# A change to a kernel

A Trainium2 kernel in raw Bass. Each change is traced through the code before it is run; then its result is given, and at the end why.

## The inputs

The reference program's inputs, by name, type and shape:

~~~text
x: float32 [4, 512, 128]
cond_1024: float32 [4, 128]
ctx_1024: float32 [4, 77, 128]
mask_BxS2_bf1: bool [4, 77]
mask_SxS_bk0: bool [512, 512]
L0_xcond_adaLN_W: float32 [128, 1152]
L0_xcond_adaLN_b: float32 [1152]
L0_xcond_norm1_w: float32 [128]
L0_xcond_qkv_W: float32 [128, 384]
L0_xcond_attn_out_W: float32 [128, 128]
L0_xcond_normc_w: float32 [128]
L0_xcond_cq_W: float32 [128, 128]
L0_xcond_ck_W: float32 [128, 128]
L0_xcond_cv_W: float32 [128, 128]
L0_xcond_co_W: float32 [128, 128]
L0_xcond_norm2_w: float32 [128]
L0_xcond_mlp_W1: float32 [128, 512]
L0_xcond_mlp_b1: float32 [512]
L0_xcond_mlp_W2: float32 [512, 128]
L0_xcond_mlp_b2: float32 [128]
L1_xcond_w_ada: float32 [128, 1152]
L1_xcond_b_ada: float32 [1152]
L1_xcond_w_qkv: float32 [128, 384]
L1_xcond_b_qkv: float32 [384]
L1_xcond_w_so: float32 [128, 128]
L1_xcond_b_so: float32 [128]
L1_xcond_w_q: float32 [128, 128]
L1_xcond_b_q: float32 [128]
L1_xcond_w_kv: float32 [128, 256]
L1_xcond_b_kv: float32 [256]
L1_xcond_w_co: float32 [128, 128]
L1_xcond_b_co: float32 [128]
L1_xcond_w_m1: float32 [128, 1024]
L1_xcond_b_m1: float32 [1024]
L1_xcond_w_m2: float32 [512, 128]
L1_xcond_b_m2: float32 [128]
L2_xcond_Wq: float32 [128, 128]
L2_xcond_bq: float32 [128]
L2_xcond_Wkv: float32 [128, 256]
L2_xcond_bkv: float32 [256]
L2_xcond_Wp: float32 [128, 128]
L2_xcond_bp: float32 [128]
L2_xcond_Wss_q: float32 [128, 256]
L2_xcond_bss_q: float32 [256]
L2_xcond_Wss_kv: float32 [128, 256]
L2_xcond_bss_kv: float32 [256]
L3_xcond_ada_w: float32 [128, 768]
L3_xcond_ada_b: float32 [768]
L3_xcond_qkv_w: float32 [128, 384]
L3_xcond_qkv_b: float32 [384]
L3_xcond_self_o_w: float32 [128, 128]
L3_xcond_self_o_b: float32 [128]
L3_xcond_norm2_g: float32 [128]
L3_xcond_norm2_b: float32 [128]
L3_xcond_q_w: float32 [128, 128]
L3_xcond_q_b: float32 [128]
L3_xcond_kv_w: float32 [128, 256]
L3_xcond_kv_b: float32 [256]
L3_xcond_cross_o_w: float32 [128, 128]
L3_xcond_cross_o_b: float32 [128]
L3_xcond_mlp_w1: float32 [128, 512]
L3_xcond_mlp_b1: float32 [512]
L3_xcond_mlp_w2: float32 [512, 128]
L3_xcond_mlp_b2: float32 [128]
~~~

## The kernel

This version passes the check below. Parts that the changes do not touch are left out, as marked.

~~~python
import numpy as np
import concourse.bass as bass
from concourse import mybir
from contextlib import ExitStack
f32, bf16, u8 = mybir.dt.float32, mybir.dt.bfloat16, mybir.dt.uint8
ALU, ACT, AX = mybir.AluOpType, mybir.ActivationFunctionType, mybir.AxisListType
B, L, C, H, D, LC = 4, 512, 128, 16, 8, 77
PT = 128
NT = L // PT
G = 4
ITEMS = B * (H // G)
COMBOS = 6
KR = D * COMBOS
MASK0 = KR
MAX0, MAXES = 64, 3 * 4
SCALE = float(np.float32(1.0) / np.sqrt(np.float32(D)))
NEG = -float(2 ** 100)
LOW = -3.0e38
SHIFT = 32
WIN = 64
ADA = [("L0_xcond_adaLN_W", 9), ("L1_xcond_w_ada", 9), ("L2_xcond_Wss_q", 2), ("L2_xcond_Wss_kv", 2),
       ("L3_xcond_ada_w", 6)]
WTS = [("L0_xcond_qkv_W", 3), ("L0_xcond_attn_out_W", 1), ("L0_xcond_cq_W", 1), ("L0_xcond_ck_W", 1),
# ... lines 24 to 29 left out
VECS = [("L0_xcond_adaLN_b", 9), ("L0_xcond_norm1_w", 1), ("L0_xcond_normc_w", 1), ("L0_xcond_norm2_w", 1),
# ... lines 31 to 35 left out
GATES = [("L0_xcond_adaLN_b", 2), ("L0_xcond_adaLN_b", 5), ("L0_xcond_adaLN_b", 8), ("L1_xcond_b_ada", 2),
         ("L1_xcond_b_ada", 5), ("L1_xcond_b_ada", 8), ("L3_xcond_ada_b", 2), ("L3_xcond_ada_b", 5)]
ROWS = [("L0_xcond_mlp_b2", 0), ("L1_xcond_b_qkv", 2), ("L1_xcond_b_so", 0), ("L1_xcond_b_kv", 1),
# ... lines 39 to 41 left out
def starts(table):
    at, n = {}, 0
    for name, k in table:
        at[name] = n
        n += k
    return at, n
ADA_AT, N_ADA = starts(ADA)
WTS_AT, N_WTS = starts(WTS)
VEC_AT, N_VEC = starts(VECS)
N_W0 = WTS_AT["L1_xcond_w_qkv"]
PHASES = [
    dict(ln=0, proj=("L0_xcond_qkv_W", None), kv=True, att=0, rope=True),
    dict(ln=1, post=("L0_xcond_attn_out_W", None, 0), proj=("L0_xcond_cq_W", None), att=1),
    dict(ln=2, post=("L0_xcond_co_W", None, 1),
         mlp=("L0_xcond_mlp_W1", "L0_xcond_mlp_b1", "L0_xcond_mlp_W2", "L0_xcond_mlp_b2", 2, False)),
    dict(ln=3, proj=("L1_xcond_w_qkv", "L1_xcond_b_qkv"), kv=True, att=2, roll=True),
    dict(ln=4, post=("L1_xcond_w_so", "L1_xcond_b_so", 3), proj=("L1_xcond_w_q", "L1_xcond_b_q"), att=3),
    dict(ln=5, post=("L1_xcond_w_co", "L1_xcond_b_co", 4),
         mlp=("L1_xcond_w_m1", "L1_xcond_b_m1", "L1_xcond_w_m2", "L1_xcond_b_m2", 5, True)),
    dict(ln=6, proj=("L2_xcond_Wq", "L2_xcond_bq"), att=4),
    dict(ln=7, post=("L2_xcond_Wp", "L2_xcond_bp", None), proj=("L3_xcond_qkv_w", "L3_xcond_qkv_b"), kv=True,
         att=5),
    dict(ln=8, post=("L3_xcond_self_o_w", "L3_xcond_self_o_b", 6), proj=("L3_xcond_q_w", "L3_xcond_q_b"),
         att=6),
    dict(ln=9, post=("L3_xcond_cross_o_w", "L3_xcond_cross_o_b", None),
         mlp=("L3_xcond_mlp_w1", "L3_xcond_mlp_b1", "L3_xcond_mlp_w2", "L3_xcond_mlp_b2", 7, False)),
]
EPS = [1e-5, 1e-5, 1e-5, 1e-6, 1e-6, 1e-6, 1e-5, 1e-6, 1e-6, 1e-6]
LN_KV = 10
SELF, WINDOW, CROSS = "self", "window", "cross"
ATTS = [dict(kind=SELF, mask=True), dict(kind=CROSS, kc=0, mask=True), dict(kind=WINDOW),
        dict(kind=CROSS, kc=1, topk=True), dict(kind=CROSS, kc=2), dict(kind=SELF), dict(kind=CROSS, kc=3)]
CONTEXT = [("L0_xcond_ck_W", 0, "L0_xcond_cv_W", 0, None, None),
# ... lines 75 to 77 left out
BIAS = 64
# ... lines 79 to 95 left out
def with_(key):
    return [p for p, ph in enumerate(PHASES) if ph.get(key)]
STEP = {"ln": list(range(len(PHASES))), "post": with_("post"), "q": with_("proj"), "kv": with_("kv"),
        "mlp": with_("mlp")}
def nth(step, p, s):
    return B * STEP[step].index(p) + s + 1
def mlp_chunks(p):
    return 2 * NT if PHASES[p]["mlp"][5] else NT
def nth_chunk(p, s, c):
    return sum(B * mlp_chunks(x) for x in STEP["mlp"] if x < p) + s * mlp_chunks(p) + c + 1
def joined(p):
    if not PHASES[p].get("post"):
        return 0
    return 2 if ATTS[PHASES[p - 1]["att"]]["kind"] == SELF else 1
def parts_written(p, s):
    return sum(16 * (6 if PHASES[x].get("kv") else 3) for x in STEP["q"] if x <= p)
def build(nc, x, ctx_in, mask_kv, mask_ss, ada, wts, vecs, bias_rows, rope, ident_in, side_in, out):
    stack = ExitStack()
    with stack:
        def sb(name, shape, dt=f32):
            return stack.enter_context(nc.sbuf_tensor(name, shape, dt))
        def sem(name):
            return stack.enter_context(nc.semaphore(name))
        q_scr = nc.dram_tensor("q_scr", (B, C, COMBOS, L), bf16, kind="Internal").ap()
        k_scr = nc.dram_tensor("k_scr", (B, C, COMBOS, L), bf16, kind="Internal").ap()
        c_scr = nc.dram_tensor("c_scr", (len(CONTEXT), C, COMBOS, B * LC), bf16, kind="Internal").ap()
# ... lines 122 to 124 left out
        X = sb("X", [PT, B, NT, C])
        W = sb("W", [C, N_WTS, C])
        COL = sb("COL", [C, N_VEC])
        BROW = sb("BROW", [1, len(ROWS), C])
        ONES = sb("ONES", [PT, PT])
        GCOL = sb("GCOL", [C, len(GATES), B])
        GATE = sb("GATE", [PT, len(GATES), B, C])
        SCSH = sb("SCSH", [C, 2, 11, B])
        IDF = sb("IDF", [PT, PT])
        IDB = sb("IDB", [PT, PT], bf16)
        IDNEG = sb("IDNEG", [PT, PT], bf16)
        SIDE = sb("SIDE", [4, L], bf16)
        SELM = sb("SELM", [PT, G, PT], bf16)
        MROW = sb("MROW", [2, B, LC], bf16)
        WROT = sb("WROT", [C, 2, C])
        QS = sb("QS", [PT, 4, G, L], bf16)
        KS = sb("KS", [PT, 4, G, L], bf16)
        ZERO = sb("ZERO", [MAXES, L], bf16)
        P = sb("P", [PT, 2, G, L])
        UT = P
        V = sb("V", [PT, B, NT, H, D + 1])
        VC = sb("VC", [LC, len(CONTEXT), B, H, D + 1])
        VG = sb("VG", [PT, 4, NT, G, 32])
        OTS = sb("OTS", [PT, 2, L])
        ON = sb("ON", [PT, B, NT, C])
        SHARE = sb("SHARE", [PT, 6144], bf16)
        COS = SHARE[:, 0:1024].bitcast(f32)
        SIN = SHARE[:, 1024:2048].bitcast(f32)
        MASKN = SHARE[:, 2048:4096].rearrange("p (t k) -> p t k", t=NT)
        MASKT = SHARE[:, 4096:6144].rearrange("p (t k) -> p t k", t=NT)
        REST = SHARE[:, 0:4 * NT * G * LC].rearrange("p (u t h k) -> p u t h k", u=4, t=NT, h=G)
        XN = sb("XN", [PT, 2, NT, C])
        HT = sb("HT", [C, 2, L + SHIFT])
        OT_ = sb("OT_", [C, 2, L])
        TMP = sb("TMP", [PT, NT, C])
        RA = sb("RA", [C, 2, L])
        PARTS = sb("PARTS", [C, 2, 2, 3, L], bf16)
        V8 = sb("V8", [PT, 4, NT, G, 8])
        V8B = sb("V8B", [PT, 2, G, 8])
        TK = sb("TK", [PT, NT, G, LC])
        JUNK = sb("JUNK", [PT, 2, L], bf16)
        MRES = sb("MRES", [PT, 2, NT, G])
        MP = sb("MP", [PT, 4, NT, G, 3], bf16)
        MTS = sb("MTS", [PT, 4, L], bf16)
        OWN = MTS[0:MAXES, :, :].rearrange("p a b -> p (a b)")
        RC = sb("RC", [PT, 2, NT, G])
        STAT = sb("STAT", [PT, NT, 6])
        MV = sb("MV", [PT, NT, 2])
        VE = sb("VE", [PT, NT])
        RSTD = sb("RSTD", [PT, 3, NT])
        HALF = sb("HALF", [PT, NT])
        COND = sb("COND", [C, 3, B])
        PF = P[:, :, :, :].rearrange("p a b c -> p (a b c)")
        ADAW = PF[:, 0:N_WTS * 0 + 28 * C].rearrange("p (n c) -> p n c", c=C)
        CTX = OTS[0:LC, 0, :].rearrange("p (b c) -> p b c", b=B)
        CTN = OTS[0:LC, 1, :].rearrange("p (b c) -> p b c", b=B)
        TKF = TK[:, :, :, :].rearrange("p a b c -> p (a b c)")
        CXT, CZT, CREST = (TKF[:, i * B * LC:(i + 1) * B * LC] for i in range(3))
        DIAG = ON[:, 0:2, :, :]
        VROW = XN[:, 0, 0, :]
        MSKU = ON[:, 2, :, :].rearrange("p a b -> p (a b)").bitcast(u8).rearrange("p (t k) -> p t k", t=NT)
        MKU = TKF[0:2, 3 * B * LC:4 * B * LC].bitcast(u8)[:, 0:B * LC]
        SIDE32 = PF[0:4, 28 * C:28 * C + L]
        CPARTS = [t.rearrange("p a b -> p (a b)").bitcast(bf16)[:, 0:3 * B * LC].rearrange("p (s k) -> p s k", s=3)
                  for t in (JUNK[:, :, :], ON[:, 3, :, :])]
        bank = [stack.enter_context(nc.psum_tensor(f"bank{i}", [PT, 512], f32)) for i in range(2)]
        ST = [stack.enter_context(nc.psum_tensor(f"scoresT{i}", [PT, 2, 512], f32)) for i in range(2)]
        b6 = stack.enter_context(nc.psum_tensor("bank6", [PT, 512], f32))
        b7 = stack.enter_context(nc.psum_tensor("bank7", [PT, 512], f32))
# ... lines 194 to 201 left out
        dve_step, pool_step = sem("dve_step"), sem("pool_step")
        on_turned, ot_ready, out_done, post_added = (sem(n) for n in ("on_turned", "ot_ready", "out_done", "post_added"))
        stats_ready, rstd_ready, xn_ready, xn_turned, h_ready = (
            sem(n) for n in ("stats_ready", "rstd_ready", "xn_ready", "xn_turned", "h_ready"))
        proj_q, proj_k, proj_v, v_ready = (sem(n) for n in ("proj_q", "proj_k", "proj_v", "v_ready"))
        q_roped = sem("q_roped")
# ... lines 208 to 225 left out
        def wt(name, chunk=0):
            return W[:, WTS_AT[name] + chunk, :]
        def col(name, chunk=0):
            i = VEC_AT[name] + chunk
            return COL[:, i:i + 1]
        def brow(name, chunk=0):
            return BROW[0:1, ROWS.index((name, chunk)), :]
        def w_ready(eng, name):
            eng.wait_ge(ld_w0 if WTS_AT[name] < N_W0 else ld_w1, 16)
        def items(eng, body):
            with eng.Fori(0, B - 1) as it:
                for u in range(G):
                    body(it, u, False)
            for u in range(G):
                body(B - 1, u, True)
# ... lines 241 to 260 left out
        def att_of(p):
            return PHASES[p - 1].get("att") if p else None
        block = stack.enter_context(nc.Block())
        @block.sync
        def _(sp):
# ... lines 266 to 280 left out
            RUNS = {0: [(0, 3, None), (3, 2, None), (5, 1, None)],
                    1: [(0, 3, 0), (3, 2, 1), (5, 1, 2)]}
            def write_parts(dst, parts, side, done):
                for first, n, one in RUNS[side]:
                    src = parts[:, 0:n] if one is None else parts[:, one:one + 1].broadcast_to(
                        [C, n] + list(parts.shape[2:]))
                    sp.dma_start(dst[:, first:first + n], src).then_inc(done, 16)
            def context_parts(l):
                sp.wait_ge(set_dve, DVE[f"part3_{l}"])
                for first, n, one in RUNS[1]:
                    sp.dma_start(c_scr[l, :, first:first + n, :],
                                 CPARTS[l % 2][:, one:one + 1].broadcast_to([C, n, B * LC])
                                 ).then_inc(ctx_k_dma[l], 16)
            def phase(p):
                ph = PHASES[p]
                if not ph.get("proj"):
                    return
                for s in range(B):
                    if s == B - 1:
                        first_loads(ATTS[ph["att"]], p)
                    for side in range(2 if ph.get("kv") else 1):
                        sp.wait_ge(part3[side], nth("kv" if side else "q", p, s))
                        write_parts((k_scr if side else q_scr)[s], PARTS[:, s % 2, side], side, scratch_written[s])
                    if p == 0 and s:
                        context_parts(s - 1)
# ... lines 306 to 339 left out
            def attention(a, p):
                for s in range(1, B):
                    sp.wait_ge(scratch_written[s], parts_written(p, s))
                ahead = a["LA"] - 1
                def max_to_q(it, u):
                    it, u = (it, u) if u < G else (it + 1, u - G)
                    sp.wait_ge(max_copied, it * G + (a["item0"] + u + 1))
                    sp.dma_start(QS[MAX0:MAX0 + MAXES, u, :, :],
                                 MTS[0:MAXES, u:u + 1, :].broadcast_to([MAXES, G, L])).then_inc(max_rows[u], 16)
                def step(it, u, last):
                    more = not (last and u + ahead >= G)
                    if a["kind"] == SELF and more:
                        max_to_q(it, u + ahead)
                    if not last:
                        sp.wait_ge(t_scored, it * (2 * G * a["KT"]) + (a["t0"] + 2 * a["KT"] * (u + 1)))
                        load(a, it + 1, u)
                if a["kind"] == SELF:
                    max_to_q(0, 0)
                if a["k"] == 0:
                    context_parts(3)
                items(sp, step)
# ... lines 361 to 370 left out
        def _(pe):
# ... lines 372 to 376 left out
            def modulation(first, chunks):
                for n in chunks:
                    raw = n < ADA_AT["L1_xcond_w_ada"]
                    mm = pe.matmul(bk[0 if first else 1][:, n * B:n * B + B], ADAW[:, n, :],
                                   COND[:, 0 if raw else 2, :], start=True, stop=True)
                mm.then_inc(set_pe, 1)
            modulation(True, range(2))
            def gate(n):
                pe.wait_ge(set_dve, DVE[f"diag{n}"])
                pe.matmul(bk[n % 2], ONES[:, :], DIAG[:, n % 2, :, :].rearrange("p a b -> p (a b)"),
                          start=True, stop=True).then_inc(set_pe, 1)
# ... lines 388 to 396 left out
            def turn_context(src):
                for b in range(B):
                    mm = pe.transpose(bk[0][:, b * LC:b * LC + LC], src[:, b, :], IDF[0:LC, 0:LC])
                mm.then_inc(set_pe, 1)
# ... lines 401 to 412 left out
            def free(dve_step, act_step):
                if dve_step:
                    pe.wait_ge(set_dve, DVE[dve_step])
                if act_step:
                    pe.wait_ge(set_act, ACTS[act_step])
            def extra(s):
                if s == 1:
                    pe.wait_ge(consts, CONSTS["ONES"])
                    modulation(False, range(2, N_ADA))
                elif s == 2:
                    pe.wait_ge(ld_ctx, 16)
                    free("scales", None)
                    turn_context(CTX)
                    context(0)
                    free("rest_0", "v_0")
                    gate(0)
                    gate(1)
                elif s == 3:
                    pe.wait_ge(ld_brow, 16)
                    free("rest_0", "gate1")
                    turn_masks()
                    free(None, "mask3")
                    gate(2)
                    gate(3)
                    free(None, "gate3")
                    context(1)
                elif s == 4:
                    free("rest_1", "v_1")
                    gate(4)
                    gate(5)
                    free("ctxn", "gate5")
                    turn_context(CTN)
                    context(2)
                elif s == 5:
                    free("rest_2", "v_2")
                    gate(6)
                    gate(7)
                    free(None, "gate7")
                    context(3)
            def entry(p):
                k = att_of(p)
                if k is not None:
                    att_over(pe, k, m_reduced)
# ... lines 456 to 474 left out
            def turn_xn(p, s):
                pe.wait_ge(xn_ready, nth("ln", p, s))
                if s >= 1:
                    pe.wait_ge(h_ready, nth("ln", p, s - 1))
# ... lines 479 to 482 left out
                for t in range(NT):
                    mm = pe.transpose(bk[2][:, t * PT:t * PT + PT], XN[:, s % 2, t, :], IDF[:, :])
                mm.then_inc(xn_turned, 1)
            def project(p, s):
                ph = PHASES[p]
# ... lines 488 to 550 left out
            def phase(p):
                is_mlp = "mlp" in PHASES[p]
                for s in range(B + 2):
                    joins = "post" in PHASES[p] and joined(p) <= s < B
                    if joins:
                        turn_on(p, s)
                    if s >= 2:
                        (up if is_mlp else project)(p, s - 2)
                    if joins:
                        project_out(p, s)
                    if 1 <= s <= B:
                        turn_xn(p, s - 1)
                    if s >= 2 and is_mlp:
                        down(p, s - 2)
                    if p == 0:
                        extra(s)
# ... lines 567 to 662 left out
                def b7_free(it, u, maxes, outs):
                    pe.wait_ge(max_copied, it * G + (a["item0"] + u + maxes))
                    pe.wait_ge(o_normed, it * G + (a["item0"] + u + outs))
# ... lines 666 to 675 left out
                        def t(pr):
                            if kt + 1 < KT:
                                t_scores(it, u, kt + 1, pr)
                            elif left > 1:
                                t_scores(it, u + 1, 0, pr)
# ... lines 681 to 736 left out
        def _(act):
            ACT_ID, ACT_EXP = ACT.Identity, ACT.Exp
# ... lines 739 to 757 left out
            def part2_of(l):
                act.wait_ge(set_dve, DVE[f"rest_{l}"])
                act.activation(CPARTS[l % 2][:, 1], CREST, ACT.Copy).then_inc(set_act, 1)
            def gate(n):
                act.wait_ge(set_pe, PES[f"gate{n}"])
                act.activation(GATE[:, n, :, :], bk[n % 2].rearrange("p (b c) -> p b c", b=B), ACT.Copy
                               ).then_inc(set_act, 1)
            def extra(s):
                if s == 2:
                    act.wait_ge(set_pe, PES["cxt"])
                    act.activation(CXT, bk[0][:, 0:B * LC], ACT.Copy).then_inc(set_act, 1)
                    part1_and_v(0)
                    gate(0)
                    gate(1)
                elif s == 3:
                    part2_of(0)
                    for kt in range(NT):
                        act.wait_ge(set_pe, PES[f"mask{kt}"])
                        act.activation(MASKT[:, kt, :], bk[kt % 2].bitcast(bf16)[:, 0:L], ACT.Copy
                                       ).then_inc(set_act, 1)
                    gate(2)
                    gate(3)
                    part1_and_v(1)
                elif s == 4:
                    part2_of(1)
                    gate(4)
                    gate(5)
                    act.wait_ge(set_pe, PES["czt"])
                    act.wait_ge(set_dve, DVE["scales"])
                    for b in range(B):
                        i = act.activation(CZT[:, b * LC:b * LC + LC], bk[0][:, b * LC:b * LC + LC], ACT_ID,
                                           scale=SCSH[:, 0, LN_KV, b:b + 1], bias=SCSH[:, 1, LN_KV, b:b + 1])
                    i.then_inc(set_act, 1)
                    part1_and_v(2)
                elif s == 5:
                    part2_of(2)
                    gate(6)
                    gate(7)
                    part1_and_v(3)
                    part2_of(3)
            def post(p, s):
                act.wait_ge(on_turned, nth("post", p, s))
                if s >= 2:
                    act.wait_ge(out_done, nth("post", p, s - 2))
                if PHASES[p - 1].get("roll"):
                    act.activation(OT_[:, s % 2, SHIFT:L], bk[0][:, 0:L - SHIFT], ACT.Copy)
                    act.activation(OT_[:, s % 2, 0:SHIFT], bk[0][:, L - SHIFT:L], ACT.Copy).then_inc(ot_ready, 1)
                else:
                    act.activation(OT_[:, s % 2, :], bk[0], ACT.Copy).then_inc(ot_ready, 1)
            def scaled(p, s):
                ln = PHASES[p]["ln"]
                sc, sh = SCSH[:, 0, ln, s:s + 1], SCSH[:, 1, ln, s:s + 1]
                act.wait_ge(xn_turned, nth("ln", p, s))
                if p == 0:
                    act.wait_ge(set_dve, DVE["scale0"])
                if p or s >= 2:
                    h_last_read(act, *((p, s - 2) if s >= 2 else (p - 1, s + 2)))
                if PHASES[p].get("roll"):
# ... lines 816 to 851 left out
            def phase(p):
                for s in range(B + 2):
                    if "post" in PHASES[p] and joined(p) <= s < B:
                        post(p, s)
                    if s >= 2:
                        (mlp if "mlp" in PHASES[p] else first_parts)(p, s - 2)
                    if 1 <= s <= B:
                        scaled(p, s - 1)
                    if p == 0:
                        extra(s)
            def attention(a, p):
                KT, KP, LA, kind = a["KT"], a["KP"], a["LA"], a["kind"]
                act.preload_act_table(ACT_EXP)
                def exps(it, u, kt):
                    n = KT * u + kt
                    for pr in range(2):
                        act.wait_ge(t_scored, it * (2 * G * KT) + (a["t0"] + 2 * n + pr + 1))
                        act.wait_ge(pv_done, it * (G * KT) + (a["u0"] + n - 1))
                        act.activation(P[0:KP, n % 2, 2 * pr:2 * pr + 2, :], ST[pr][0:KP, :, :], ACT_EXP, scale=SCALE
                                       ).then_inc(exp_done, 1)
                def copy_max(it, u):
                    it, u = (it, u) if u < G else (it + 1, u - G)
                    act.wait_ge(max_turned, it * G + (a["item0"] + u + 1))
                    act.wait_ge(t_scored, it * (2 * G * KT) + (a["t0"] + 2 * KT * (u - 3)))
                    act.activation(MTS[0:MAXES, u, :], b7[:, :].bitcast(bf16)[0:3 * G, 0:L], ACT.Copy
                                   ).then_inc(max_copied, 1)
                def copy_out(it, u):
                    act.wait_ge(pv_done, it * (G * KT) + (a["u0"] + KT * (u + 1)))
                    act.wait_ge(o_turned, it * G + (a["item0"] + u - 1))
                    act.activation(OTS[:, u % 2, :], b6[:, :], ACT.Copy).then_inc(ot_copied, 1)
                def item(it, u, last, first=False):
                    left = G - u if last else 2 * G
                    for kt in range(KT):
                        exps(it, u, kt)
                        if kt == 0 and not first:
                            copy_out(it, u - 1)
                        if kt == (2 if first and kind == SELF else 0) and left > LA - 1:
                            copy_max(it, u + LA - 1)
                        if last and u == G - 1 and kt < joined(p + 1):
                            post(p + 1, kt)
                for u in range(LA - 1):
                    copy_max(0, u)
                for u in range(G):
                    item(0, u, False, first=(u == 0))
                with act.Fori(1, B - 1) as it:
                    for u in range(G):
                        item(it, u, False)
                for u in range(G):
                    item(B - 1, u, True)
                copy_out(B - 1, G - 1)
            for p in range(len(PHASES)):
                phase(p)
                if "att" in PHASES[p]:
                    attention(ATTS[PHASES[p]["att"]], p)
        @block.vector
        def _(dve):
            steps = [0]
            def link(i):
                steps[0] += 1
                i.then_inc(dve_step, 1)
                dve.wait_ge(dve_step, steps[0])
            for s in (m_reduced, o_inverted, o_normed, top_found, top_read):
                dve.sem_inc(s, BIAS)
            cond = COL[:, VEC_AT["cond_1024"]:VEC_AT["cond_1024"] + B]
            dve.wait_ge(ld_id, 16)
            dve.tensor_copy(IDB[:, :], IDF[:, :])
            dve.tensor_scalar(IDNEG[:, :], IDF[:, :], NEG, None, ALU.mult)
            dve.wait_ge(set_act, 2)
            dve.tensor_copy(COND[:, 0, :], cond)
            link(dve.tensor_scalar(COND[:, 1, :], COND[:, 1, :], 1.0, None, ALU.add))
            link(dve.reciprocal(COND[:, 1, :], COND[:, 1, :]))
            dve.tensor_tensor(COND[:, 2, :], cond, COND[:, 1, :], ALU.mult).then_inc(set_dve, 1)
            mod0, mod = (bk[i][:, 0:128].rearrange("p (n b) -> p n b", b=B) for i in range(2))
            def put(kind, ln, ada_name, chunk, bias_name, plus=0.0):
                src = mod0 if ada_name == "L0_xcond_adaLN_W" and chunk < 2 else mod
                return dve.tensor_scalar(SCSH[:, kind, ln, :], src[:, ADA_AT[ada_name] + chunk, :],
                                         col(bias_name, chunk), plus, ALU.add, ALU.add)
            def layer0_scale(j, w):
                put(1, j, "L0_xcond_adaLN_W", 3 * j, "L0_xcond_adaLN_b")
                link(put(0, j, "L0_xcond_adaLN_W", 3 * j + 1, "L0_xcond_adaLN_b", 1.0))
                return dve.tensor_scalar(SCSH[:, 0, j, :], SCSH[:, 0, j, :], col(w), None, ALU.mult)
            def scales():
                dve.wait_ge(set_pe, PES["mod"])
                for n, (bias_name, chunk) in enumerate(GATES):
                    ada_name = {"L0_xcond_adaLN_b": "L0_xcond_adaLN_W", "L1_xcond_b_ada": "L1_xcond_w_ada",
                                "L3_xcond_ada_b": "L3_xcond_ada_w"}[bias_name]
                    dve.tensor_scalar(GCOL[:, n, :], mod[:, ADA_AT[ada_name] + chunk, :], col(bias_name, chunk),
                                      None, ALU.add)
                for j, w in enumerate(("L0_xcond_normc_w", "L0_xcond_norm2_w")):
                    layer0_scale(1 + j, w)
                for j in range(3):
                    put(1, 3 + j, "L1_xcond_w_ada", 3 * j, "L1_xcond_b_ada")
                    put(0, 3 + j, "L1_xcond_w_ada", 3 * j + 1, "L1_xcond_b_ada", 1.0)
                for ln, ada_name, bias_name in ((6, "L2_xcond_Wss_q", "L2_xcond_bss_q"),
                                                (LN_KV, "L2_xcond_Wss_kv", "L2_xcond_bss_kv")):
                    put(0, ln, ada_name, 0, bias_name, 1.0)
                    put(1, ln, ada_name, 1, bias_name)
                for ln, chunk in ((7, 0), (9, 3)):
                    put(1, ln, "L3_xcond_ada_w", chunk, "L3_xcond_ada_b")
                    put(0, ln, "L3_xcond_ada_w", chunk + 1, "L3_xcond_ada_b", 1.0)
                dve.tensor_copy(SCSH[:, 0, 8, :], col("L3_xcond_norm2_g").broadcast_to([C, B]))
                dve.tensor_copy(SCSH[:, 1, 8, :], col("L3_xcond_norm2_b").broadcast_to([C, B])
                                ).then_inc(set_dve, 1)
                dve.wait_ge(set_dve, DVE["scales"])
            def diag(n):
                if n >= 2:
                    dve.wait_ge(set_pe, PES[f"gate{n - 2}"])
                dve.tensor_tensor(DIAG[:, n % 2, :, :], IDF[:, None, :].broadcast_to([C, B, C]),
                                  GCOL[:, n, :][:, :, None].broadcast_to([C, B, C]), ALU.mult
                                  ).then_inc(set_dve, 1)
            def rotated_weights():
                dve.wait_ge(ld_w0, 16)
                for i in range(2):
                    w = wt("L0_xcond_qkv_W", i).rearrange("p (h d) -> p h d", d=D)
                    r = WROT[:, i, :].rearrange("p (h d) -> p h d", d=D)
                    dve.tensor_scalar(r[:, :, 0:D // 2], w[:, :, D // 2:D], -1.0, None, ALU.mult)
                    last = dve.tensor_copy(r[:, :, D // 2:D], w[:, :, 0:D // 2])
                last.then_inc(set_dve, 1)
            def masks():
                dve.wait_ge(ld_side, 16)
                dve.tensor_copy(SIDE[:, :], SIDE32)
                dve.wait_ge(ld_mask, 32)
                dve.tensor_scalar(MROW[:, :, :].rearrange("p b k -> p (b k)"), MKU, -NEG, NEG, ALU.mult,
                                  ALU.add)
                dve.tensor_scalar(MASKN, MSKU, -NEG, NEG, ALU.mult, ALU.add).then_inc(set_dve, 1)
            def normalise_context():
                dve.wait_ge(ld_ctx, 16)
                for b in range(B):
                    i = dve.bn_stats(STAT[0:LC, b, :], CTX[:, b, :])
                link(i)
                for b in range(B):
                    i = dve.bn_aggr(MV[0:LC, b, :], STAT[0:LC, b, :])
                i.then_inc(set_dve, 1)
                dve.wait_ge(set_dve, DVE["cstat"])
                dve.wait_ge(set_pool, 1)
                for b in range(B):
                    i = dve.tensor_scalar(CTN[:, b, :], CTX[:, b, :], MV[0:LC, b, 0:1], RSTD[0:LC, 2, b:b + 1],
                                          ALU.subtract, ALU.mult)
                i.then_inc(set_dve, 1)
                dve.wait_ge(set_dve, DVE["ctxn"])
            def rest_of(l):
                kb = CONTEXT[l][4]
                dve.wait_ge(set_act, ACTS[f"part1_{l}"])
                if kb:
                    i = dve.scalar_tensor_tensor(out=CREST, in0=bk[0][:, 0:B * LC], scalar=col(kb),
                                                 in1=CPARTS[l % 2][:, 0], op0=ALU.add, op1=ALU.subtract)
                else:
                    i = dve.tensor_tensor(CREST, bk[0][:, 0:B * LC], CPARTS[l % 2][:, 0], ALU.subtract)
                i.then_inc(set_dve, 1)
            def part3_of(l):
                dve.wait_ge(set_act, ACTS[f"part2_{l}"])
                dve.wait_ge(set_dve, DVE[f"rest_{l}"])
                dve.tensor_tensor(CPARTS[l % 2][:, 2], CREST, CPARTS[l % 2][:, 1], ALU.subtract
                                  ).then_inc(set_dve, 1)
                dve.wait_ge(set_dve, DVE[f"part3_{l}"])
            def extra(s):
                if s == 0:
                    dve.wait_ge(set_pe, PES["mod0"])
                    layer0_scale(0, "L0_xcond_norm1_w").then_inc(set_dve, 1)
                    rotated_weights()
                elif s == 1:
                    masks()
                    dve.memset(VG[:, :, :, :, :], 0.0)
                    scales()
                elif s == 2:
                    diag(0)
                    diag(1)
                    rest_of(0)
                    diag(2)
                    diag(3)
                elif s == 3:
                    part3_of(0)
                    rest_of(1)
                    normalise_context()
                    diag(4)
                    diag(5)
                elif s == 4:
                    part3_of(1)
                    rest_of(2)
                    diag(6)
                    diag(7)
                elif s == 5:
                    part3_of(2)
                    rest_of(3)
                    part3_of(3)
            def post(p, s):
                gate = PHASES[p]["post"][2]
                dve.wait_ge(out_done, nth("post", p, s))
                ps = bk[1].rearrange("p (t c) -> p t c", t=NT)
                if gate is None:
                    dve.tensor_tensor(X[:, s, :, :], ps, X[:, s, :, :], ALU.add).then_inc(post_added, 1)
                else:
                    link(dve.tensor_tensor(TMP[:, :, :], ps,
                                           GATE[:, gate, s, :][:, None, :].broadcast_to([PT, NT, C]), ALU.mult))
                    dve.tensor_tensor(X[:, s, :, :], TMP[:, :, :], X[:, s, :, :], ALU.add).then_inc(post_added, 1)
                dve.wait_ge(post_added, nth("post", p, s))
            def stats(p, s):
                if p == 0:
                    dve.wait_ge(ld_x[s], 16)
                if p or s:
                    dve.wait_ge(xn_ready, nth("ln", p, s) - 1)
                    dve.wait_ge(rstd_ready, nth("ln", p, s) - 1)
                for t in range(NT):
                    i = dve.bn_stats(STAT[:, t, :], X[:, s, t, :])
                link(i)
                for t in range(NT):
                    i = dve.bn_aggr(MV[:, t, :], STAT[:, t, :])
                i.then_inc(stats_ready, 1)
            def normalise(p, s):
                dve.wait_ge(rstd_ready, nth("ln", p, s))
                if p or s >= 2:
                    dve.wait_ge(xn_turned, nth("ln", p, s) - 2)
                dve.wait_ge(stats_ready, nth("ln", p, s))
                for t in range(NT):
                    i = dve.tensor_scalar(XN[:, s % 2, t, :], X[:, s, t, :], MV[:, t, 0:1], RSTD[:, s % 2, t:t + 1],
                                          ALU.subtract, ALU.mult)
                i.then_inc(xn_ready, 1)
            def join(p, s):
                if "post" in PHASES[p]:
                    post(p, s)
                stats(p, s)
                normalise(p, s)
            def rests(p, s):
                ph = PHASES[p]
                bias = ph["proj"][1]
                sides = range(2 if ph.get("kv") else 1)
                if ph.get("rope"):
                    dve.wait_ge(ld_rope, 16)
                    for side in sides:
                        dve.wait_ge((proj_q, proj_k)[side], s + 1)
                        if s:
                            dve.wait_ge(part3[side], s)
                        dve.tensor_tensor(RA[:, side, :], bk[5 if side else 3], COS, ALU.mult)
                        link(dve.tensor_tensor(TMP[:, :, :].rearrange("p a b -> p (a b)"), bk[6 if side else 4], SIN,
                                               ALU.mult))
                        dve.tensor_tensor(RA[:, side, :], RA[:, side, :], TMP[:, :, :].rearrange("p a b -> p (a b)"),
                                          ALU.add).then_inc(q_roped, 1)
                        dve.wait_ge(q_roped, 2 * s + side + 1)
                for side in sides:
                    n = nth("kv" if side else "q", p, s)
                    src = RA[:, side, :] if ph.get("rope") else bk[5 if side else 3]
                    dve.wait_ge(part1[side], n)
                    if n >= 2:
                        dve.wait_ge(part3[side], n - 1)
                    if bias:
                        i = dve.scalar_tensor_tensor(out=RA[:, side, :], in0=src, scalar=col(bias, side),
                                                     in1=PARTS[:, s % 2, side, 0, :], op0=ALU.add, op1=ALU.subtract)
                    else:
                        i = dve.tensor_tensor(RA[:, side, :], src, PARTS[:, s % 2, side, 0, :], ALU.subtract)
                    i.then_inc(rest1[side], 1)
                for side in sides:
                    dve.wait_ge(part2[side], nth("kv" if side else "q", p, s))
                    dve.tensor_tensor(PARTS[:, s % 2, side, 2, :], RA[:, side, :], PARTS[:, s % 2, side, 1, :],
                                      ALU.subtract).then_inc(part3[side], 1)
            def glu(p, s):
                w1, b1, _, _, gate, glu = PHASES[p]["mlp"]
                if glu:
                    for j in range(NT):
                        dve.wait_ge(act_done, ACT_FROM[p] + NT * s + j + 1)
                        dve.wait_ge(up_done, nth_chunk(p, s, 2 * j + 1))
                        dve.scalar_tensor_tensor(out=UT[:, s % 2, j, :], in0=bk[3 + (2 * j + 1) % 4],
                                                 scalar=col(b1, NT + j), in1=UT[:, s % 2, j, :], op0=ALU.add,
                                                 op1=ALU.mult).then_inc(glu_done, 1)
            def mlp_add(p, s):
                gate = PHASES[p]["mlp"][4]
                dve.wait_ge(down_done, nth("mlp", p, s))
                ps = bk[7].rearrange("p (t c) -> p t c", t=NT)
                link(dve.tensor_tensor(TMP[:, :, :], ps, GATE[:, gate, s, :][:, None, :].broadcast_to([PT, NT, C]),
                                       ALU.mult))
                dve.tensor_tensor(X[:, s, :, :], TMP[:, :, :], X[:, s, :, :], ALU.add).then_inc(mlp_added, 1)
                dve.wait_ge(mlp_added, nth("mlp", p, s))
            def phase(p):
                is_mlp = "mlp" in PHASES[p]
                for s in range(B + 2):
                    if s >= 2:
                        (glu if is_mlp else rests)(p, s - 2)
                    if joined(p) <= s < B:
                        join(p, s)
                    if s >= 2 and is_mlp:
                        mlp_add(p, s - 2)
                    if p == 0:
                        extra(s)
            def attention(a, p):
                KT, CM, kind = a["KT"], a["CM"], a["kind"]
                def reduce(it, u, c, first=False):
                    it, u = (it, u) if u < G else (it + 1, u - G)
                    if c == 0:
                        dve.wait_ge(max_split, it * G + (a["item0"] + u - 3))
                    if a.get("topk"):
                        top16(it, u, c, first)
                        return
                    dve.wait_ge(m_scored, it * (G * CM) + (a["m0"] + CM * u + c + 1))
                    ps = bank[c % 2]
                    if kind == SELF:
                        h, qt = c // NT, c % NT
                        o = V8[:, u, qt, h, 0:1]
                        if a.get("mask"):
                            dve.wait_ge(m_reduced, it * (G * CM) + (a["m0"] + CM * u + c - 1))
                            dve.sem_inc(dve_gate, 1)
                            i = dve.tensor_tensor_reduce(JUNK[:, c % 2, :], ps[:, :], MASKN[:, qt, :], 1.0, LOW,
                                                         ALU.add, ALU.max, o)
                        else:
                            i = dve.tensor_reduce(o, ps[:, :], AX.X, ALU.max)
                    elif kind == WINDOW:
                        i = dve.tensor_reduce(V8[:, u, :, c, 0], ps[:, :].rearrange("p (t k) -> p t k", t=NT), AX.X,
                                              ALU.max)
                    else:
                        i = dve.tensor_reduce(V8[:, u, c, :, 0], ps[:, :].rearrange("p (h k) -> p h k", h=G)[:, :, 0:LC],
                                              AX.X, ALU.max)
                    i.then_inc(m_reduced, 1)
                def top16(it, u, c, first):
                    ps = bank[c % 2][:, :].rearrange("p (h k) -> p h k", h=G)
                    dve.wait_ge(m_scored, it * (G * CM) + (a["m0"] + CM * u + c + 1))
                    dve.sem_inc(dve_gate, 1)
                    dve.wait_ge(rest_marked, it * (G * CM) + (BIAS + CM * u + c - 3))
                    dve.sem_inc(dve_gate, 1)
                    for h in range(G):
                        i = dve.max(V8[:, u, c, h, :], ps[:, h, 0:LC])
                    i.then_inc(top_found, 1)
                    n = CM * u + c
                    if not first:
                        dve.wait_ge(top_read, it * (G * CM) + (BIAS + n))
                        dve.sem_inc(dve_gate, 1)
                        for h in range(G):
                            i = dve.max(V8B[:, (c - 1) % 2, h, :], TK[:, (c - 1) % NT, h, :])
                        i.then_inc(top_found, 1)
                    dve.wait_ge(top_found, it * (2 * G * CM) + (BIAS + 2 * n + 1))
                    dve.sem_inc(dve_gate, 1)
                    for h in range(G):
                        i = dve.match_replace(TK[:, c, h, :], V8[:, u, c, h, :], ps[:, h, 0:LC], LOW)
                    i.then_inc(top_read, 1)
                    if first:
                        dve.sem_inc(top_found, 1)
                    else:
                        dve.wait_ge(top_found, it * (2 * G * CM) + (BIAS + 2 * n + 2))
                        dve.sem_inc(dve_gate, 1)
                        for h in range(G):
                            i = dve.match_replace(TK[:, (c - 1) % NT, h, :], V8B[:, (c - 1) % 2, h, :],
                                                  TK[:, (c - 1) % NT, h, :], LOW)
                        i.then_inc(m_reduced, 1)
                def top16_end():
                    dve.drain()
                    for h in range(G):
                        dve.max(V8B[:, (NT - 1) % 2, h, :], TK[:, NT - 1, h, :])
                    dve.drain()
                    for h in range(G):
                        i = dve.match_replace(TK[:, NT - 1, h, :], V8B[:, (NT - 1) % 2, h, :], TK[:, NT - 1, h, :], LOW)
                    i.then_inc(m_reduced, 1)
                def norm(it, u):
                    dve.wait_ge(o_turned, it * G + (a["item0"] + u + 1))
                    ps = b7[:, :].rearrange("p (t h d) -> p t h d", t=NT, h=G)
                    dve.reciprocal(RC[:, u % 2, :, :], ps[:, :, :, D]).then_inc(o_inverted, 1)
                    dve.wait_ge(o_inverted, it * G + (a["item0"] + u + 1))
                    b, g = (it, u) if u >= 0 else (it - 1, G - 1)
                    o = ON[:, bass.ds(b, 1), :, g * G * D:(g + 1) * G * D].rearrange(
                        "p o t (h d) -> p (o t) h d", d=D)
                    dve.tensor_tensor(o, ps[:, :, :, 0:D],
                                      RC[:, u % 2, :, :][:, :, :, None].broadcast_to([PT, NT, G, D]), ALU.mult
                                      ).then_inc(o_normed, 1)
                def item(it, u, last, first=False):
                    left = G - u if last else 2 * G
                    for kt in range(KT):
                        if left > a["LA"]:
                            for c in range(kt * CM // KT, (kt + 1) * CM // KT):
                                reduce(it, u + a["LA"], c)
                            if a.get("topk") and last:
                                top16_end()
                        if kt == 0 and not first:
                            norm(it, u - 1)
                if p == 0:
                    dve.wait_ge(ctx_k_dma[2], 16 * 3)
                for u in range(a["LA"]):
                    for c in range(CM):
                        reduce(0, u, c, first=(u == c == 0))
                for u in range(G):
                    item(0, u, False, first=(u == 0))
                if p == 0:
                    dve.wait_ge(ctx_k_dma[3], 16 * 3)
                with dve.Fori(1, B - 1) as it:
                    for u in range(G):
                        item(it, u, False)
                for u in range(G):
                    item(B - 1, u, True)
                for s in range(joined(p + 1)):
                    join(p + 1, s)
                norm(B - 1, G - 1)
            for p in range(len(PHASES)):
                phase(p)
                if "att" in PHASES[p]:
                    attention(ATTS[PHASES[p]["att"]], p)
        @block.gpsimd
        def _(pool):
            def fill(tile, value):
                pool.drain()
                pool.memset(tile, value).then_inc(consts, 1)
                pool.drain()
            def clear(tile):
                fill(tile.rearrange("p a b c -> p (a b c)").bitcast(f32), 0.0)
            fill(ONES[:, :], 1.0)
            fill(HALF[:, :], -0.5)
            fill(ZERO[:, :], 0.0)
            for s in (vg_ready, max_split, rest_marked):
                pool.sem_inc(s, BIAS)
            steps = [0]
            def link(i):
                steps[0] += 1
                i.then_inc(pool_step, 1)
                pool.wait_ge(pool_step, steps[0])
            def rsqrt(var, dst, tmp, half, eps):
                link(pool.tensor_scalar(tmp, var, eps, None, ALU.add))
                return pool.tensor_tensor(dst, tmp, half, ALU.pow)
            def extra(s):
                if s == 0:
                    fill(V[:, :, :, :, :], 1.0)
                    fill(VC[:, :, :, :, :], 1.0)
                elif s == 1:
                    link(pool.memset(MTS[:, :, :], 0.0))
                    for r in range(3):
                        link(pool.affine_select(out=MTS[:, :, :], in_=MTS[:, :, :], compare_op=ALU.not_equal,
                                                fill=-1.0, base=-r, pattern=[[-3, G], [0, L]],
                                                channel_multiplier=1))
                    pool.tensor_copy(SELM[:, :, :], MTS[:, :, 0:PT])
                    pool.drain().then_inc(consts, 1)
                elif s == 2:
                    clear(KS[32:64, :, :, :])
                    clear(KS[64:PT, :, :, :])
                elif s == 3:
                    pool.wait_ge(set_dve, DVE["cstat"])
                    rsqrt(MV[0:LC, :, 1], RSTD[0:LC, 2, :], VE[0:LC, :], HALF[0:LC, :], 1e-5).then_inc(set_pool, 1)
                    pool.wait_ge(set_pool, 1)
                    clear(QS[32:64, :, :, :])
                    clear(QS[64:PT, :, :, :])
            def phase(p):
                for s in range(B):
                    pool.wait_ge(stats_ready, nth("ln", p, s))
                    if p or s >= 2:
                        pool.wait_ge(xn_ready, nth("ln", p, s) - 2)
                    if p or s:
                        pool.wait_ge(rstd_ready, nth("ln", p, s) - 1)
                    rsqrt(MV[:, :, 1], RSTD[:, s % 2, :], VE[:, :], HALF[:, :], EPS[p]).then_inc(rstd_ready, 1)
                    if p == 0:
                        extra(s)
            def attention(a, p):
                KT, KP, CM, kind = a["KT"], a["KP"], a["CM"], a["kind"]
                if PHASES[p].get("kv"):
                    pool.wait_ge(v_ready, nth("kv", p, B - 1))
                else:
                    pool.wait_ge(set_act, ACTS[f"v_{a['kc']}"])
                    pool.wait_ge(pv_done, a["u0"])
                    pool.drain()
                    pool.memset(VG[64:PT, :, :, :, :], 0.0)
                    pool.drain()
                def step(it, u, last):
                    pool.wait_ge(pv_done, it * (G * KT) + (a["u0"] + KT * (u - 3)))
                    pool.sem_inc(pool_gate, 1)
                    b = bass.ds(it, 1)
                    if kind == CROSS:
                        pool.tensor_copy(VG[0:LC, u, 0, :, 0:D + 1],
                                         VC[:, a["kc"], b, u * G:u * G + G, :].rearrange("p o h d -> p (o h) d")
                                         ).then_inc(vg_ready, 1)
                    else:
                        pool.tensor_copy(VG[:, u, :, :, 0:D + 1],
                                         V[:, b, :, u * G:u * G + G, :].rearrange("p o t h d -> p (o t) h d")
                                         ).then_inc(vg_ready, 1)
                    if a.get("topk"):
                        pool.wait_ge(t_scored, it * (2 * G * KT) + (a["t0"] + 2 * KT * (u - 3)))
                        pool.sem_inc(pool_gate, 1)
                        for c in range(CM):
                            pool.wait_ge(m_reduced, it * (G * CM) + (a["m0"] + CM * u + c + 1))
                            pool.sem_inc(pool_gate, 1)
                            pool.tensor_scalar(REST[:, u, c, :, :], TK[:, c, :, :], LOW, None, ALU.is_gt
                                               ).then_inc(rest_marked, 1)
                    pool.wait_ge(m_reduced, it * (G * CM) + (a["m0"] + CM * (u + 1)))
                    pool.sem_inc(pool_gate, 1)
                    pool.wait_ge(max_turned, it * G + (a["item0"] + u - 3))
                    pool.sem_inc(pool_gate, 1)
                    mx = V8[:, u, :, :, 0]
                    pool.tensor_copy(MP[:, u, :, :, 0], mx)
                    pool.drain()
                    pool.tensor_tensor(MRES[:, 0, :, :], mx, MP[:, u, :, :, 0], ALU.subtract)
                    pool.drain()
                    pool.tensor_copy(MP[:, u, :, :, 1], MRES[:, 0, :, :])
                    pool.drain()
                    pool.tensor_tensor(MP[:, u, :, :, 2], MRES[:, 0, :, :], MP[:, u, :, :, 1], ALU.subtract
                                       ).then_inc(max_split, 1)
                with pool.Fori(0, B) as it:
                    for u in range(G):
                        step(it, u, False)
            for s in (m_scored, max_turned, t_scored, pv_done, o_turned):
                pool.sem_inc(s, BIAS)
            for p in range(len(PHASES)):
                phase(p)
                if "att" in PHASES[p]:
                    attention(ATTS[PHASES[p]["att"]], p)
def values(steps):
    return {name: i + 1 for i, name in enumerate(steps.split())}
PES = values("vectors mod0 mod cxt k_0 v_0 gate0 gate1 mask0 mask1 mask2 mask3 gate2 gate3 k_1 v_1"
             " gate4 gate5 czt k_2 v_2 gate6 gate7 k_3 v_3")
ACTS = values("col exp cxt part1_0 v_0 gate0 gate1 part2_0 mask0 mask1 mask2 mask3 gate2 gate3 part1_1 v_1"
              " part2_1 gate4 gate5 czt part1_2 v_2 part2_2 gate6 gate7 part1_3 v_3 part2_3")
DVE = values("cond scale0 rot mask scales diag0 diag1 rest_0 diag2 diag3 part3_0 rest_1 cstat ctxn diag4 diag5"
             " part3_1 rest_2 diag6 diag7 part3_2 rest_3 part3_3")
CONSTS = values("ONES HALF ZERO V VC OWN KS32 KS64 QS32 QS64")
ACT_FROM = {p: sum(B * NT for x in STEP["mlp"] if x < p) for p in STEP["mlp"]}
def prior_write(p, s):
    if s >= 2:
        return s - 2, parts_written(p, s - 2)
    i = STEP["q"].index(p)
    return (s + 2, parts_written(STEP["q"][i - 1], s + 2)) if i else None
def kernel(**inputs):
    import concourse.bacc as _bacc
    from concourse.bass_utils import run_bass_kernel_spmd as _run
    nc = _bacc.Bacc("TRN2", target_bir_lowering=False, num_devices=1)
    def chunked(name, n):
        w = np.asarray(inputs[name])
        return w.reshape(C, n, C) if w.shape[0] == C else w.reshape(n, C, C).transpose(1, 0, 2)
    def vec(name, chunk):
        return np.asarray(inputs[name]).reshape(-1, C)[chunk]
    d = D // 2
    freq = np.float32(1.0) / np.float32(10000.0) ** (np.arange(0, D, 2, dtype=np.float32) / D)
    angle = np.outer(np.arange(L // 2, dtype=np.float32), freq)
    angle = np.concatenate([angle, angle], axis=-1)
    table = [np.tile(fn(angle).astype(np.float32).T, (H, 2)) for fn in (np.cos, np.sin)]
    odd = (np.arange(L) // WIN % 2).astype(np.float32)
    arrays = {
        "x": np.asarray(inputs["x"]), "ctx": np.asarray(inputs["ctx_1024"]),
        "mask_kv": np.asarray(inputs["mask_BxS2_bf1"]), "mask_ss": np.asarray(inputs["mask_SxS_bk0"]),
        "ada": np.concatenate([chunked(*e) for e in ADA], axis=1),
        "wts": np.concatenate([chunked(*e) for e in WTS], axis=1),
        "vecs": np.concatenate([np.asarray(inputs[n]).reshape(-1, C) for n, _ in VECS], axis=0),
        "bias_rows": np.stack([vec(*e) for e in ROWS])[None],
        "rope": np.concatenate(table, axis=1),
        "ident": np.eye(PT, dtype=np.float32),
        "side": np.stack([1 - odd, odd, NEG * odd, NEG * (1 - odd)]).astype(np.float32),
    }
    arrays = {f"in_{k}": np.ascontiguousarray(v) for k, v in arrays.items()}
    args = [nc.dram_tensor(k, v.shape, mybir.dt.from_np(v.dtype), kind="ExternalInput").ap()
            for k, v in arrays.items()]
    o = nc.dram_tensor("out_0", (B, L, C), f32, kind="ExternalOutput").ap()
    build(nc, *args, o)
    return _run(nc, [arrays], core_ids=[0]).results[0]["out_0"]
~~~

## The check

Each version is built for the chip and then run in the instruction-level simulator with its race detector on. The run must end, and the outputs must be finite and agree with the reference within bounds. A version can fail by a data race, a semaphore race, a deadlock, NaN or inf, wrong values, a read of memory that it has not written, or a refusal by the build. The simulator fills memory that was never written with NaN and refuses most reads of bytes that still belong to an earlier tile. The race detector takes semaphore waits and drains, with what follows from them, as order. Queue order serves between TensorE's matmuls and transposes, except in the row-tile case below; on another engine it does not order a compute instruction's write after an earlier compute instruction's read, whatever the distance. It also counts as data races, when nothing orders them, two engines on one PSUM bank and 32-partition quadrant, reads included; two matmuls from different row tiles of one tiling mode into one bank and quadrant; and two Pool instructions in which different Q7 cores both read or both write the same 16 partitions, the cores being counted from each operand's start partition. A wait on an engine's compute instruction covers its earlier compute instructions. Most reads of SBUF or PSUM bytes last written under another tensor's name are refused, padding included.

## Change 1, to the kernel above

~~~diff
--- before.py
+++ after.py
@@ -975,6 +975,7 @@
                                   ALU.add)
                 dve.tensor_scalar(MASKN, MSKU, -NEG, NEG, ALU.mult, ALU.add).then_inc(set_dve, 1)
             def normalise_context():
+                dve.wait_ge(xn_ready, nth("ln", 0, B - 1))
                 dve.wait_ge(ld_ctx, 16)
                 for b in range(B):
                     i = dve.bn_stats(STAT[0:LC, b, :], CTX[:, b, :])
@@ -1057,20 +1058,10 @@
                 for t in range(NT):
                     i = dve.bn_aggr(MV[:, t, :], STAT[:, t, :])
                 i.then_inc(stats_ready, 1)
-            def normalise(p, s):
-                dve.wait_ge(rstd_ready, nth("ln", p, s))
-                if p or s >= 2:
-                    dve.wait_ge(xn_turned, nth("ln", p, s) - 2)
-                dve.wait_ge(stats_ready, nth("ln", p, s))
-                for t in range(NT):
-                    i = dve.tensor_scalar(XN[:, s % 2, t, :], X[:, s, t, :], MV[:, t, 0:1], RSTD[:, s % 2, t:t + 1],
-                                          ALU.subtract, ALU.mult)
-                i.then_inc(xn_ready, 1)
             def join(p, s):
                 if "post" in PHASES[p]:
                     post(p, s)
                 stats(p, s)
-                normalise(p, s)
             def rests(p, s):
                 ph = PHASES[p]
                 bias = ph["proj"][1]
@@ -1284,11 +1275,16 @@
             def phase(p):
                 for s in range(B):
                     pool.wait_ge(stats_ready, nth("ln", p, s))
+                    if p or s:
+                        pool.wait_ge(xn_ready, nth("ln", p, s) - 1)
+                    rsqrt(MV[:, :, 1], RSTD[:, s % 2, :], VE[:, :], HALF[:, :], EPS[p]).then_inc(rstd_ready, 1)
+                    pool.wait_ge(rstd_ready, nth("ln", p, s))
                     if p or s >= 2:
-                        pool.wait_ge(xn_ready, nth("ln", p, s) - 2)
-                    if p or s:
-                        pool.wait_ge(rstd_ready, nth("ln", p, s) - 1)
-                    rsqrt(MV[:, :, 1], RSTD[:, s % 2, :], VE[:, :], HALF[:, :], EPS[p]).then_inc(rstd_ready, 1)
+                        pool.wait_ge(xn_turned, nth("ln", p, s) - 2)
+                    for t in range(NT):
+                        i = pool.tensor_scalar(XN[:, s % 2, t, :], X[:, s, t, :], MV[:, t, 0:1],
+                                               RSTD[:, s % 2, t:t + 1], ALU.subtract, ALU.mult)
+                    i.then_inc(xn_ready, 1)
                     if p == 0:
                         extra(s)
             def attention(a, p):
~~~

### Trace

1. The diff, hunk by hunk.
- `normalise_context`: a DVE wait on `xn_ready` at `nth("ln", 0, B - 1)` = 4 is added before it writes STAT and MV.
- DVE `normalise` and its call in `join` go. With them go the DVE waits on `rstd_ready` n, `xn_turned` n-2 and `stats_ready` n, and the DVE writes of XN.
- Pool `phase`: the wait on `xn_ready` becomes n-1, and the wait on `rstd_ready` n-1 becomes a wait on n after `rsqrt`. Waits on `xn_turned` n-2, four `pool.tensor_scalar` into `XN[:, s % 2, t, :]`, and the increment of `xn_ready` are added.

2. Counts. The sole printed increment of `xn_ready` is now Pool's, one per (p, s). With B = 4, phase 0 gives 1..4, phase 1 gives 5..8, and phase 9 ends at 40. That matches `nth("ln", p, s)`, so `turn_xn` keeps its target. Each Pool increment follows a wait on the previous value. Could two increments meet one wait? `if p or s: pool.wait_ge(xn_ready, n - 1)` closes that.

3. Pool's own hazards. Trip p=0, s=0: wait `stats_ready` 1, add into VE, `link`, pow into RSTD[0], wait `rstd_ready` 1, then four reads of MV, RSTD and X. The read after write on RSTD is waited for, as Pool needs. Trip s=1: the wait on `xn_ready` 1 precedes VE's rewrite, and `rstd_ready` 1 was waited for already, covering pow's read of VE. Trip s=2 rewrites RSTD[0], last read at s=0; `xn_ready` 2 covers it. Last trip p=9, s=3: n = 40, with waits on 39 for `xn_ready` and 38 for `xn_turned`. In `extra(3)`, the small rsqrt touches VE after `rstd_ready` 4, and `set_pool` 1 is waited for before phase 1.

4. XN against PE. XN[0] is read by `turn_xn(0, 0)`, which increments `xn_turned` to 1; Pool at s=2 has n=3 and waits for 1. At p=1, s=0, n=5 and the wait for 3 is the turn of (0,2), the last reader of slot 0. At p=1, s=1 the wait for 4 covers (0,3) in slot 1. The slots fit.

5. Does the first Pool write of XN race with VROW, which is `XN[:, 0, 0, :]`? The setup lines using VROW are left out. DVE performed `dve.wait_ge(set_act, 2)` (past "col") before its first stats, and Pool waits for `stats_ready` 1. Whatever order DVE had obtained passes on to Pool. The DMA of X travels the same way: `dve.wait_ge(ld_x[s], 16)` precedes the bn_stats behind `stats_ready`.

6. MV and STAT on DVE. `stats(p, s)` waits for `xn_ready` n-1, so Pool's pointer reads of MV[:, t, 0:1] have ended before bn_aggr rewrites them. The removed `stats_ready` wait also ordered bn_aggr's read of STAT before the next bn_stats. `xn_ready` n-1 is raised only after Pool waited for `stats_ready` n-1, so that order follows transitively. `normalise_context` is the other writer: its bn_stats and bn_aggr come after `stats(0, 3)`, with Pool possibly still reading MV for s=3. The new wait for 4 orders both. After it, DVE reads MV for CTN and waits for "ctxn", and Pool's read of MV is covered by `set_pool` 1.

7. X is now read by Pool and written by DVE. Could DVE overwrite X[:, s] while Pool reads it? In an MLP phase the writer `mlp_add(p, s)` waits for `down_done` of (p, s). That product is computed from HT, which comes from the transposed XN that `turn_xn` waited for. `down` and `up` are left out, but the data chain and PE's instruction sequence put `turn_xn(p, s)` first. In an attention phase the next writer is `post(p + 1, s)`, behind `out_done` of that later phase, and PE has passed all four `turn_xn` by then. In the other direction, `post` and `mlp_add` writes come before `stats_ready`.

8. Other things the removed DVE waits may have carried. TMP is guarded by `post_added`, `mlp_added` and `q_roped`. RA and PARTS by `part1`, `part2`, `part3`. V8 by `max_split`, ON and RC by `o_turned`, `o_inverted` and `o_normed`. None of these printed guards uses `rstd_ready` or `xn_turned`. A consumer that takes `xn_ready` n as proof of DVE's progress still gets everything up to `stats`, including `post`'s read of bank 1.

9. Deadlock in phase 0? DVE `extra(3)` waits for `xn_ready` 4. Pool at s=3 needs `stats_ready` 4, already issued by `join(0, 3)`, and `xn_turned` 2. DVE has passed `rests(0, 1)`, which needs `proj_q` 2, and PE issues `project(0, 1)` at s=3, after `turn_xn(0, 1)` at s=2. So 2 has been reached. Pool raises 4 before its own `extra(3)` waits for "cstat"; the placement of XN above `extra(s)` breaks the possible circle. At s=0..2 Pool's extras wait for no other engine.

10. Deadlock at an attention's end? After SELF attention, `joined` is 2: DVE runs stats(p+1, 0), then stats(p+1, 1) must wait for XN of s=0, all before `norm(B-1, G-1)`. Pool must leave its attention first. Its last step at it=3, u=3 needs all `m_reduced`, `pv_done` and `max_turned` at u-3, i.e. through item 12 of 0..15; none needs the final norm. Before the edit DVE waited for Pool's `rstd_ready` at the same place. Pool then needs `xn_turned` of (p, 2) and (p, 3), long done. For s=2 it waits for `turn_xn(p+1, 0)`, while DVE only needs XN of s=1 for stats(p+1, 2). DVE is held less than before.

11. Q7 cores. All new operands start at partition 0 and span 128, so core k meets only 16k..16k+15, in X, MV, RSTD and XN alike. The neighbours starting at 32 or 64, the `clear` calls on KS and QS and the memset of `VG[64:PT]`, have drains on both sides. The context operands start at 0.

12. Legality. X, XN, MV and RSTD are fp32 in SBUF; Pool has no PSUM operand here. Pointer scalars on Pool's `tensor_scalar` are new, of matching dtype; the Trainium skill does not say they are barred on this engine. The Trainium skill's GPSIMD page makes it slower than VectorE on elementwise work and lets the two contend for a port, which costs time only. The arithmetic, subtract then multiply, is unchanged, and no space is added.

13. Weighing. No fault is found. The riskiest access is Pool's read of MV at p=0, s=3 against `normalise_context`'s rewrite, closed by `dve.wait_ge(xn_ready, nth("ln", 0, B - 1))`. Next is the STAT rewrite, closed transitively through `xn_ready` n-1. Residual doubt lies in omitted helpers and the pointer-scalar form on Pool. The forecast is a pass.

Verdict before the run: it passes the check (chance of passing: 88 in 100).

### Result

The version passed the check. It also gave the right result on a Trainium2 chip.

## Why change 1 passed

A near version failed with a data race:

~~~text
RaceCondition: Single-core race (core 0)
WRITE(MV) without proper synchronization with prior op READ(MV) which is Pool instruction #36, but this WRITE is only synchronized with Pool instructions through #33.
Prior Instruction I-17369 :  PL TensorScalarPtr wait:S[xn_ready]>=3 out=[dt.float32@VE_set:[[4, 128], [1, 4]]] in=[dt.float32@MV_set+1:[[8, 128], [2, 4]], 0.00001] op0=AluOpType.add reverse0=False op1=AluOpType.bypass reverse1=False apply_transpose=False is_tensor_scalar_addr=False is_scalar_tensor_tensor=False is_tensor_tensor_scan=False negate_second_output=False  update:S[pool_step]++1
[cut]
~~~

From that version to this one:

~~~diff
--- before.py
+++ after.py
@@ -976,4 +976,5 @@
                 dve.tensor_scalar(MASKN, MSKU, -NEG, NEG, ALU.mult, ALU.add).then_inc(set_dve, 1)
             def normalise_context():
+                dve.wait_ge(xn_ready, nth("ln", 0, B - 1))
                 dve.wait_ge(ld_ctx, 16)
                 for b in range(B):
~~~

The easiest place to break is MV in phase 0. `stats(0, 3)` raises `stats_ready` to 4. Pool then reads `MV[:, :, 1]` in `rsqrt` and `MV[:, t, 0:1]` in four `tensor_scalar`. DVE meanwhile goes on to `extra(3)`, where `normalise_context` rewrites `MV[0:LC, b, :]`.

Before the move, DVE's own `normalise(0, 3)` waited for `rstd_ready` 4, which covered Pool's variance read, and DVE itself read the means. With `normalise` gone, DVE's last relevant waits are those in `stats(0, 3)`: `xn_ready` 3 and `rstd_ready` 3. These cover only s = 2.

The near version lacks exactly `dve.wait_ge(xn_ready, nth("ln", 0, B - 1))`. Its message shows a Pool add with `wait:S[xn_ready]>=3`, reading MV at offset 1 with 0.00001, which is `rsqrt` at p = 0, s = 3. The message as cut does not locate the unsynchronised MV write; the repair does, since its only line is a wait in `normalise_context`, whose one write of MV is `bn_aggr`. The added wait for 4 is met only after Pool's last XN write of s = 3, so all its MV reads are done.

Every other MV rewrite is in `stats`, behind `xn_ready` n - 1. The deciding rule, from the check's statement and the message, is that a write must be ordered after another engine's earlier read.

The trace in hindsight. The forecast was right. Step 6 decided it: it took `normalise_context` as the other writer of MV and closed it with the wait for 4, the line whose absence the near version reports.

Step 10 is false in "through item 12 of 0..15". At it = 3, u = 3 the `pv_done` wait is 12 * KT above `a["u0"]` and the `max_turned` wait is 12 above `a["item0"]`, so they need items 0 to 11. The conclusion that the final `norm` is not needed stands.

Steps 7 and 9 rested partly on the left-out `down`, `project_out` and `project`. The pass settles for this version the doubt in step 12 about pointer scalars on Pool, in the build, the simulator and on the chip.

To carry over. When reads of a small shared buffer move from one engine to another, find every later writer of that buffer, one-off setup code included, and check that it waits for the new reader and not for a step whose wait left with the removed block.
